# A change to a kernel

A Trainium2 kernel in raw Bass. Each change is traced through the code before it is run; then its result is given, and at the end why.

## The inputs

The reference program's inputs, by name, type and shape:

~~~text
L0_attn_x: float32 [1, 1024, 512]
L0_attn_wq_a: float32 [128, 512]
L0_attn_q_a_ln_w: float32 [128]
L0_attn_wq_b: float32 [4096, 128]
L0_attn_wkv_a: float32 [96, 512]
L0_attn_kv_a_ln_w: float32 [32]
L0_attn_wkv_b: float32 [6144, 32]
L0_attn_wo: float32 [512, 4096]
L0_ffn_gate_w: int32 [1376, 512]
L0_ffn_gate_s: float32 [1]
L0_ffn_up_w: int32 [1376, 512]
L0_ffn_up_s: float32 [1]
L0_ffn_down_w: int32 [512, 1376]
L0_ffn_down_s: float32 [1]
L0_c: float32 [1, 512]
L0_wmod: float32 [512, 3072]
~~~

## The kernel

This version passes the check below. Parts that the changes do not touch are left out, as marked.

~~~python
import concourse.bass as bass
from concourse import mybir
from concourse.alu_op_type import AluOpType as ALU
from contextlib import ExitStack
import math
import numpy as np
F32 = mybir.dt.float32
F32R = mybir.dt.float32r
BF16 = mybir.dt.bfloat16
I32 = mybir.dt.int32
ACT = mybir.ActivationFunctionType
AX = mybir.AxisListType
P = 128
S, D, H = 1024, 512, 32
R, L, HALF = 128, 32, 32
NOPE, VD = 64, 128
I = 1376
G, HG = 8, 4
KR = 2 * HALF + L
KD = D // P
NS = S // P
QB = 512
# ... lines 23 to 27 left out
MASKED = -1e30
# ... lines 29 to 32 left out
ROWS = R + KR + 2 * HALF
KV = R + 2 * HALF
COLUMN_PARTS, ROW_PARTS = [1, 0, 4, 3], [2, 5]
def maxima_parts():
    parts = []
    for qt in range(NS):
        for lo in range(0, (qt + 1) * P, 512):
# ... lines 40 to 48 stand in the diff
def width(s):
    qb, kt = STEPS[s]
    return min(QB, (qb + 1) * QB - kt * P)
def units_of(s):
    return width(s) // P
def first_tile(s):
# ... lines 55 to 59 left out
DIAGONALS = [s for s in range(NSTEP) if first_tile(s) == STEPS[s][1]]
UNITS = [(s, i) for s in range(NSTEP) for i in range(units_of(s))]
NUNIT = len(UNITS)
VALUE_LAG, ADD_LAG = 3, 2
def due(n, lag):
    return [((n - lag) // NUNIT * -1, s) for s in range(NSTEP) if UNITS.index((s, units_of(s) - 1)) == (n - lag) % NUNIT]
# ... lines 66 to 71 left out
class Signals:
    def __init__(self, sem):
        self.c, self.crow, self.small, self.rope, self.tables, self.wa = (
            sem("c_loaded"), sem("c_rows_loaded"), sem("small_loaded"), sem("rope_loaded"), sem("tables_loaded"), sem("wa_loaded"))
        self.x = [sem(f"x_tile{st}") for st in range(NS)]
        self.wm = [sem(f"wmod{n}_loaded") for n in range(6)]
        self.w, self.xr, self.wv = sem("weights_loaded"), sem("x_reloaded"), sem("wv_loaded")
        self.wo = [sem("wo_even_loaded"), sem("wo_odd_loaded")]
        self.const, self.one, self.silu, self.silur, self.scb = (
            sem("constants"), sem("bias_row"), sem("silu_c"), sem("silu_rows"), sem("scb"))
        self.lnq, self.bias = sem("lnq_scaled"), sem("projection_bias")
        self.m, self.mc = sem("bias_products"), sem("mod_columns")
        self.mv, self.sq, self.rs, self.xn = sem("moments"), sem("roots"), sem("rstd"), sem("x_normal")
        self.wah, self.wal = sem("wa_high"), sem("wa_low")
        self.tr, self.hi, self.lo = sem("h_turned"), sem("h_high"), sem("h_low")
        self.pj, self.ss, self.rt, self.inv = sem("projected"), sem("squares"), sem("rms_roots"), sem("rms_inverse")
        self.cr, self.kr, self.t2 = sem("latents_read"), sem("key_made"), sem("latents_turned")
# ... lines 89 to 98 stand in the diff
        self.o, self.rd, self.no = sem("values_copied"), sem("sums_inverted"), sem("values_normal")
        self.mh, self.gt = sem("fold_high"), sem("gate_floor")
        self.ah, self.al, self.y, self.yr, self.yg = (
            sem("attn_high"), sem("attn_low"), sem("products"), sem("products_gated"), sem("residual"))
        self.mv2, self.sq2, self.rs2, self.xn2 = sem("moments2"), sem("roots2"), sem("rstd2"), sem("x_normal2")
        self.tr2, self.full2, self.hi2, self.lo2 = sem("h2_turned"), sem("h2_full"), sem("h2_high"), sem("h2_low")
        self.fw = [sem("ffn_even_loaded"), sem("ffn_odd_loaded")]
        self.fh, self.fl, self.fdh, self.fdl = sem("ffn_high"), sem("ffn_low"), sem("down_high"), sem("down_low")
        self.fg, self.fu, self.fsg, self.fhid = sem("gate"), sem("up"), sem("silu_gate"), sem("hidden")
        self.hh, self.hl = sem("hidden_high"), sem("hidden_low")
        self.y2, self.yr2, self.ot = sem("down"), sem("down_gated"), sem("out_tile")
        self.st = [sem("stored_even"), sem("stored_odd")]
class Memory:
    def __init__(self, nc):
        self.nc = nc
        self.at = 16512
        take = self.take
        self.ident = take("ident", [P, P])
        self.ones = take("ones", [P, L])
        self.gate_a = take("gate_a", [P, D])
        self.gate_b = take("gate_b", [P, D])
        self.lnq = take("lnq", [P, 1])
        self.cT = take("cT", [P, KD])
        self.silu_c = take("silu_c", [P, KD])
# ... lines 123 to 132 stand in the diff
        self.rstd = take("rstd", [P, NS])
        queries = self.at
        self.Q = take("Q", [P, 2, 2, NQB, HG, QB], F32R)
        self.TQ = take("TQ", [P, 3, 2, S], F32R)
        wide = self.at
        self.wide = take("wide", [P, NC, S])
        rest = self.at
        self.KH = take("KH", [P, S], F32R)
        self.KL = take("KL", [P, S], F32R)
        self.V = take("V", [P, NS, L])
        late = self.at
        self.QNH = take("QNH", [P, S], F32R)
        self.QNL = take("QNL", [P, S], F32R)
        self.sin = take("sin", [P, S])
        self.cos = take("cos", [P, S])
        big = self.at
        self.PR = take("PR", [P, 3, HG, QB])
# ... lines 150 to 160 stand in the diff
        folded_end = self.at
        self.NM = take("NM", [HG * NS, P], F32R)
# ... lines 163 to 168 stand in the diff
        self.WAL = take("WAL", [P, KD, ROWS], F32R)
        self.bias = take("bias", [1, 2, ROWS], F32R)
        self.oner = take("oner", [1, P], F32R)
        self.rope_k = take("rope_k", [P, NS, 2, 2 * HALF])
        self.lnkv = take("lnkv", [P, L])
        self.squares = take("squares", [P, 2, R + L])
# ... lines 175 to 178 left out
        self.key = take("key", [P, 2, KR])
        low_early = take("low_early", [P, NS // 2, KD, P], F32R)
        assert self.at <= rest
        self.at = big + 4 * 2 * HG * QB
        low_late = take("low_late", [P, NS // 2, KD, P], F32R)
        self.hL = [low_early[:, st] for st in range(NS // 2)] + [low_late[:, st] for st in range(NS // 2)]
        self.at = queries + 4 * 2 * S * HG
        self.x = take("x_in", [P, NS, D])
        self.hH = take("hH", [P, NS, KD, P], F32R)
        assert self.at <= queries + 4 * 4 * S * HG
# ... lines 189 to 195 stand in the diff
        self.WI = take("WI", [P, 2, 2, KD, P], I32)
        self.DI = take("DI", [P, 2, D], I32)
        self.at = big
        self.AH = take("AH", [P, 2, G, P], F32R)
        self.AL = take("AL", [P, 2, G, P], F32R)
        self.Y = take("Y", [P, 2, D])
        self.xn2 = take("xn2", [P, 2, D])
        self.full2 = take("full2", [P, 2, KD, P])
        self.at = big
        self.DH = take("DH", [P, NCH, D], F32R)
        self.DL = take("DL", [P, NCH, D], F32R)
        self.at = rest
        self.Y2 = take("Y2", [P, 2, D])
        self.OT = take("OT", [P, 2, D])
        assert self.at <= late
        self.x1 = self.TQ[:, 0:2].bitcast(F32).rearrange("p b l (n d) -> p (b l n) d", d=D)
        self.wo_slot = self.TQ[:, 2].bitcast(F32)
        self.MH = self.Q[:, 0, 0].rearrange("p f h q -> p (f h) q")
        self.ML = self.Q[:, 0, 1].rearrange("p f h q -> p (f h) q")
        self.h2H, self.h2L = [self.Q[:, 1, hl].rearrange("p f h q -> p (f h q)").rearrange("p (k s) -> p k s", s=S)
                              for hl in range(2)]
        self.attn = self.wide[:, 0:G, :]
        self.SUM = [self.wide[:, G:G + 2, :].rearrange("p c (h q) -> p (c h) q", q=QB), self.PR[:, 2]]
        self.scb = self.RD[:].rearrange("p (k n) -> p k n", k=KD)
# ... lines 220 to 226 stand in the diff
        self.hid_rest = self.wo_slot[:, 1, :]
        self.HH, self.HL = [[self.hidden_part(hl, b) for b in range(2)] for hl in range(2)]
    def take(self, name, shape, dt=F32):
        size = 2 if dt == BF16 else 4
        for n in shape[1:]:
            size *= n
        offset = self.at
        self.at += (size + 31) // 32 * 32
        assert self.at <= 229344, name
        return self.nc.alloc_sbuf_tensor_at(name, shape, dt, offset=offset)
    def hidden_part(self, hl, b):
        whole = self.Q[:, b, hl].rearrange("p f h q -> p (f h q)")
        lo = whole.shape[1] // 2 if b == 0 else 0
        return whole[:, lo:lo + NCH * P].rearrange("p (c n) -> p c n", n=P)
    def key_parts(self, b):
        return self.key[:, b].rearrange("p (n c) -> p c n", c=3)
    def slot(self, s):
        qb, kt = STEPS[s]
        return self.SUM[qb] if kt == 0 else self.PR[:, ADDS.index(s) % 2]
    def out_of(self, g, qb):
        return self.attn[:, g, qb * QB:(qb + 1) * QB]
QUERY_PLACES = [(0.10, ("w", 0), 0.5), (0.105, ("w", 1), 0.15), (0.11, ("w", 2), 0.15), (0.26, ("even", 0), 1.2),
                (0.29, ("odd", 0), 1.2), (0.34, ("lat", 0), 1.3), (0.38, ("split", 0), 0.0),
# ... lines 250 to 262 stand in the diff
        places += group_places(w, [(0.06 + 0.1 * m, ("fold", m), 1.3) for m in range(G)])
        places += group_places(w, [(0.3 + 0.3 * n, ("gate", n), 2.5) for n in range(2)])
        places += group_places(w, [(0.38 + 0.06 * (KD * n + d), ("mod", 2 + n, d), 0.6) for n in range(2) for d in range(KD)])
    else:
        places += group_places(w + 1, maxima_places(0.04, 0.78))
        if w < G - 2:
            places += group_places(w + 2, QUERY_PLACES)
    if w > 0:
        places += [(0.15, ("den", w - 1, 1), 0.7), (0.16, ("inv", w - 1, 1), 0.8), (0.24, ("norm", w - 1, 1), 0.0)]
    places += [(0.42, ("den", w, 0), 0.7), (0.43, ("inv", w, 0), 0.8), (0.50, ("norm", w, 0), 0.0)]
    places.sort(key=lambda x: x[0])
    table = []
    free = 0.0
    for n in range(NUNIT):
        place = (n + 1) / NUNIT
        for ago, s in SUMS[n]:
            if s in ADDS:
                free = max(free, place) + (HG * width(s) / 960 + 0.07) / WINDOW_US
        names = []
        while places and (n == NUNIT - 1 or max(places[0][0], free - SLACK) <= place):
            _, name, busy = places.pop(0)
            names.append(name)
            free = max(free, place) + busy / WINDOW_US
# ... lines 286 to 302 left out
TURN = side_turns()
DEN0 = {w: TURN[("den", w, 0)] for w in range(G)}
DEN1 = {w: TURN[("den", w, 1)] for w in range(G)}
def bank_of(turn):
    return 5 + turn % 3
def freed(key):
    return TURN[key] // 3 + 1
def sp_program(nc, t, out, M, S_):
    sp = nc.sync
    def wait_free(engine, key):
        engine.wait_ge(S_.free[TURN[key] % 3], freed(key))
    def load_columns(n):
        sp.dma_start(M.mod_c[n], t["wmod_c"][n]).then_inc(S_.wm[n], 16)
    def load_rows(n):
        sp.wait_ge(S_.mc, n + 1)
        sp.dma_start(M.mod_r[n], t["wmod_r"][n]).then_inc(S_.wm[4 + n], 16)
    def load_weights(g):
        if g > 0:
            sp.wait_ge(S_.wl, g)
        sp.dma_start(M.WP[:], t["wq_pe"][g]).then_inc(S_.w, 16)
        sp.dma_start(M.WN[:].rearrange("p h r -> p (h r)"), t["wq_nope"][g]).then_inc(S_.w, 16)
        sp.dma_start(M.WK[:].rearrange("p h r -> p (h r)"), t["wk"][g]).then_inc(S_.w, 16)
    def send_queries(g, hf):
        cols = slice(hf * QB, hf * QB + QB)
        sp.wait_ge(S_.tl, 2 * g + hf + 1)
        if g > 1:
            sp.wait_ge(S_.sc, NEXP * (g - 2) + (FIRST_EXP[4] if hf == 0 else NEXP))
        for h in range(HG):
            sp.dma_start(M.Q[0:KR, g % 2, :, hf, h, :].bitcast(F32),
                         M.TQ[h * L:(h + 1) * L, :, :, cols].bitcast(F32)).then_inc(S_.q[hf][h], 16)
    def send_maxima(g):
        wait_free(sp, ("rows", g))
        sp.dma_start(M.Q[KR:KR + 1, g % 2, 0].rearrange("p f h (n q) -> p (f h n) q", q=P).bitcast(F32),
                     M.NM[:].bitcast(F32)).then_inc(S_.nd, 16)
    def load_wo(m):
        if m >= 2:
            sp.wait_ge(S_.side, TURN[("fold", G - 1, m - 2)] + 1)
        sp.dma_start(M.WO[m % 2], t["wo"][m].rearrange("p (h d) -> p h d", h=HG)).then_inc(S_.wo[m % 2], 16)
    def load_chunk(ch):
        b, m = ch % 2, P if ch < NC else IT
        for k, name in ((0, "gate_w"), (1, "up_w")):
            sp.dma_start(M.WI[:, b, k, :, 0:m], t[name][:, :, ch * P:ch * P + m]).then_inc(S_.fw[b], 16)
        sp.dma_start(M.DI[0:m, b, :], t["down_w"][ch * P:ch * P + m, :]).then_inc(S_.fw[b], 16)
    xt = t["x"].rearrange("(n p) d -> p n d", p=P)
    sp.dma_start(M.cT[:], t["c"]).then_inc(S_.c, 16)
    sp.dma_start(M.c_rows[:], t["c_rows"]).then_inc(S_.crow, 16)
    load_columns(0)
    for st in range(NS):
        sp.dma_start(M.x[:, st, :], xt[:, st, :]).then_inc(S_.x[st], 16)
        if st == 0:
            load_columns(1)
            sp.dma_start(M.WA[:], t["wa"]).then_inc(S_.wa, 16)
        if st == 2:
            sp.dma_start(M.rope_k[:], t["rope_k"]).then_inc(S_.rope, 16)
            for dst, name in ((M.lnkv, "lnkv"), (M.lnq, "lnq"), (M.ffn_s, "ffn_s")):
                sp.dma_start(dst[:], t[name]).then_inc(S_.small, 16)
    load_weights(0)
    sp.dma_start(M.cos[:], t["cos"]).then_inc(S_.tables, 16)
    sp.dma_start(M.sin[:], t["sin"]).then_inc(S_.tables, 16)
# ... lines 362 to 364 left out
    sp.wait_ge(S_.one, 1)
# ... lines 366 to 369 left out
    for w in range(G):
# ... lines 371 to 373 left out
            send_queries(w + 1, 1)
        if w < G - 2:
            send_queries(w + 2, 0)
        if w == G - 2:
            for hf in range(2):
# ... lines 379 to 385 stand in the diff
            load_columns(3)
        if w < G - 1:
            send_maxima(w + 1)
    for m in range(2, G):
        load_wo(m)
    sp.wait_ge(S_.mc, 2 + 2 * KD)
    load_chunk(0)
    load_chunk(1)
    for ch in range(2, NCH):
        sp.wait_ge(S_.fl, ch - 1)
        sp.wait_ge(S_.fdl, ch - 1)
        load_chunk(ch)
    for st in range(NS):
        sp.wait_ge(S_.ot, st + 1)
        sp.dma_start(out[st * P:(st + 1) * P, :], M.OT[:, st % 2]).then_inc(S_.st[st % 2], 16)
    sp.wait_ge(S_.nd, 16 * G)
    for b in range(2):
        sp.wait_ge(S_.st[b], 16 * NS // 2)
def pe_program(nc, M, PS, S_):
# ... lines 405 to 417 left out
    def turn_inputs(st):
        b = st % 2
        pe.wait_ge(S_.xn, st + 1)
        if st >= 2:
            pe.wait_ge(S_.lo, st - 1)
# ... lines 423 to 425 left out
    def project_inputs(st):
# ... lines 427 to 431 left out
        pe.wait_ge(S_.lo, st + 1)
# ... lines 433 to 442 left out
    def turn_latents(st):
        b = st % 2
        half = PS[:, 4, :]
# ... lines 446 to 449 left out
        pe.transpose(half[0:KR, P:2 * P], M.key[:, b, :], M.ident[:]).then_inc(S_.t2, 1)
    def side_bank(turn):
        if turn >= 3:
            pe.wait_ge(S_.free[turn % 3], turn // 3)
        return PS[:, bank_of(turn), :]
    def fold_nope(g, i):
        bank = side_bank(TURN[("w", g, i)])
        pe.wait_ge(S_.w, 48 * (g + 1))
        for h in ((0, 1), (2,), (3,))[i]:
            ins = pe.matmul(bank[:, h * L:(h + 1) * L], M.WN[:, h, :], M.WK[:, h, :], start=True, stop=True)
        ins.then_inc(S_.side, 1)
    def project_queries(kind, g, hf):
        block = ("even", "odd", "lat").index(kind)
        cols = slice(hf * 512, hf * 512 + 512)
        bank = side_bank(TURN[(kind, g, hf)])
        pe.wait_ge(S_.wl, g + 1)
        if g == 0:
            pe.wait_ge(S_.ql, NS // 2 * (hf + 1))
        for k, (w, q) in enumerate(((M.WH, M.QNH), (M.WL, M.QNH), (M.WH, M.QNL))):
            ins = pe.matmul(bank, w[:, block * P:(block + 1) * P], q[:, cols], start=(k == 0), stop=(k == 2))
        ins.then_inc(S_.side, 1)
# ... lines 471 to 490 stand in the diff
        for h in range(HG):
            ins = pe.matmul(bank[h * L:(h + 1) * L, :], M.ones[:], M.SUM[qb][:, h, :], start=True, stop=True)
        ins.then_inc(S_.side, 1)
    def fold_values(m):
        bank = side_bank(TURN[("fold", G - 1, m)])
        pe.wait_ge(S_.wv, 16)
        pe.wait_ge(S_.wo[m % 2], 16 * (m // 2 + 1))
        for h in range(HG):
            ins = pe.matmul(bank[h * L:(h + 1) * L, :], M.WV[:, m, h, :], M.WO[m % 2][:, h, :], start=True, stop=True)
        ins.then_inc(S_.side, 1)
    def side(key):
        kind, g = key[0:2]
        if kind == "w":
            fold_nope(g, key[2])
        elif kind in ("even", "odd", "lat"):
# ... lines 506 to 512 left out
        elif kind == "modrow":
            mod_rows(key[2], side_bank(TURN[key])).then_inc(S_.side, 1)
# ... lines 515 to 517 left out
        for _ in range(times):
            pe.matmul(PS[:, 3, :], M.maskb[:], M.identb[:].unsqueeze(1).broadcast_to([P, HG, P]), start=True, stop=True)
    def scores(w, s, i):
        qb, kt = STEPS[s]
        e = FIRST_EXP[s] + i // 2
        turn = NEXP * w + e
        if i % 2 == 0 and turn >= 2:
            pe.wait_ge(S_.p, turn - 1)
        if s == 0 and i == 0:
            pe.wait_ge(S_.nd, 16 * (w + 1))
# ... lines 528 to 530 left out
        dst = PS[:, 2 * (turn % 2) + i % 2, :]
        diagonal = i == 0 and s in DIAGONALS
        pe.matmul(dst, M.KH[0:KR + 1, ks], M.Q[0:KR + 1, w % 2, 0, qb, :, qs], start=True, stop=False)
        pe.matmul(dst, M.KL[0:KR, ks], M.Q[0:KR, w % 2, 0, qb, :, qs], start=False, stop=False)
        ins = pe.matmul(dst, M.KH[0:KR, ks], M.Q[0:KR, w % 2, 1, qb, :, qs], start=False, stop=not diagonal)
# ... lines 536 to 539 left out
    def values(w, s):
# ... lines 541 to 545 left out
        for h in range(HG):
            ins = pe.matmul(PS[h * L:(h + 1) * L, 4, QB - wd:QB], M.V[:, kt, :], M.slot(s)[:, h, 0:wd],
# ... lines 548 to 553 left out
    for st in range(NS + 1):
        if st < NS:
            project_inputs(st)
        if st + 2 < NS:
            turn_inputs(st + 2)
        if st > 0:
            turn_latents(st - 1)
        for key in INPUT_STEPS.get(st, ()):
# ... lines 562 to 568 stand in the diff
        if key == ("part", 0, 0):
            keep_busy(8)
        side(key)
        if key[0] == "part" and key[2] % 2 == 1:
            keep_busy(1)
    keep_busy(10)
    for w in range(G):
        for n, (s, i) in enumerate(UNITS):
# ... lines 577 to 580 left out
            for name in TABLES[w][n]:
                side(name)
# ... lines 583 to 602 left out
    for b in range(3):
        pe.wait_ge(S_.free[b], (len(TURN) + 2 - b) // 3)
# ... lines 605 to 613 left out
        for w, hf in ((0, 0), (1, 0), (0, 1), (1, 1)) if ch == 0 else ((0, 0), (0, 1), (1, 0), (1, 1)):
# ... lines 615 to 643 left out
def act_program(nc, t, M, PS, S_):
# ... lines 645 to 663 left out
    def h_high(st):
        act.wait_ge(S_.tr, st + 1)
        act.activation(M.hH[:, st].rearrange("p k n -> p (k n)"), PS[:, st % 2, :], ACT.Copy).then_inc(S_.hi, 1)
    def roots(st):
        b = st % 2
        bank = PS[:, 2 + b, :]
# ... lines 670 to 672 left out
        act.activation(M.squares[:, b, 0:R], bank[:, 0:R], ACT.Square, scale=R ** -0.5,
                       accum_out=M.ms[:, b, 0:1]).then_inc(S_.ss, 1)
        act.activation(M.squares[:, b, R:], bank[:, KV:KV + L], ACT.Square, scale=L ** -0.5,
# ... lines 676 to 678 left out
    def latents_high(st):
        b = st % 2
        cols = slice(st * P, (st + 1) * P)
        half = PS[:, 4, :]
        act.wait_ge(S_.t2, st + 1)
        act.activation(M.QNH[:, cols], half[:, 0:P], ACT.Copy)
        act.activation(M.KH[0:KR, cols], half[0:KR, P:2 * P], ACT.Copy).then_inc(S_.qh, 1)
    def weights_high(g):
        act.wait_ge(S_.wf, g + 1)
# ... lines 688 to 722 stand in the diff
        turn = NEXP * w + e
        act.wait_ge(S_.sc, turn + 1)
        if i == 0 and kt == 0:
            if w > 0:
                act.wait_ge(S_.side, (DEN0, DEN1)[qb][w - 1] + 1)
        elif i == 0:
            j = ADDS.index(s)
# ... lines 730 to 736 left out
    def empty(w, qb):
        act.wait_ge(S_.pv, NSTEP * w + (4 if qb == 0 else NSTEP))
        act.activation(M.out_of(w, qb), PS[:, 4, :], ACT.Copy).then_inc(S_.o, 1)
# ... lines 740 to 758 left out
        for key in INPUT_STEPS.get(st, ()):
            side(key)
    for key in FIRST_QUERIES[1] + FIRST_MAXIMA:
# ... lines 762 to 773 left out
    def attn_high(st):
# ... lines 775 to 777 left out
        act.activation(M.AH[:, st % 2], M.attn[:, :, st * P:(st + 1) * P], ACT.Copy).then_inc(S_.ah, 1)
# ... lines 779 to 801 left out
    def chunk_high(ch):
# ... lines 803 to 806 left out
        act.activation(M.FH[:, b, :, :, 0:m], M.WI[:, b, :, :, 0:m], ACT.Copy).then_inc(S_.fh, 1)
    def down_high(ch):
        m = P if ch < NC else IT
        act.activation(M.DH[0:m, ch, :], M.DI[0:m, ch % 2, :], ACT.Copy).then_inc(S_.fdh, 1)
# ... lines 811 to 817 left out
    def hidden_high(st, rest):
        b = st % 2
        if not rest:
            if st >= 2:
                act.wait_ge(S_.y2, st - 1)
            act.activation(M.HH[b][:, 0:NC, :], M.wide[:, :, st * P:(st + 1) * P], ACT.Copy).then_inc(S_.hh, 1)
        else:
            act.activation(M.HH[b][0:IT, NC, :], M.hid_rest[0:IT, st * P:(st + 1) * P], ACT.Copy).then_inc(S_.hh, 1)
# ... lines 826 to 848 left out
def dve_program(nc, M, PS, S_):
    dve = nc.vector
    def moments(st):
# ... lines 852 to 855 left out
    def inverse_root(st):
# ... lines 857 to 859 left out
        dve.tensor_scalar(M.shift[:, st:st + 1], M.mv[:, st, 0:1], M.rstd[:, st:st + 1], -1.0, ALU.mult,
                          ALU.mult).then_inc(S_.rs, 1)
# ... lines 862 to 880 left out
    def shift_split():
# ... lines 882 to 884 left out
        dve.tensor_tensor(M.bias[:, 1, :], PS[0:1, 5, 0:ROWS], M.bias[:, 0, :].bitcast(F32), ALU.subtract).then_inc(S_.bias, 1)
    def h_low(st):
        dve.wait_ge(S_.hi, st + 1)
        dve.tensor_tensor(M.hL[st].rearrange("p k n -> p (k n)"), PS[:, st % 2, :],
                          M.hH[:, st].rearrange("p k n -> p (k n)").bitcast(F32), ALU.subtract).then_inc(S_.lo, 1)
    def scale(st):
        b = st % 2
        bank = PS[:, 2 + b, :]
# ... lines 893 to 901 left out
        dve.scalar_tensor_tensor(out=M.key_parts(b)[:, 2], in0=bank[:, KV:KV + L], scalar=M.rms[:, b, 1:2],
                                 in1=M.lnkv[:], op0=ALU.mult, op1=ALU.mult).then_inc(S_.cr, 1)
    def latents_low(st):
        b = st % 2
        cols = slice(st * P, (st + 1) * P)
        half = PS[:, 4, :]
        dve.wait_ge(S_.qh, st + 1)
        dve.tensor_tensor(M.QNL[:, cols], half[:, 0:P], M.QNH[:, cols].bitcast(F32), ALU.subtract)
        dve.tensor_tensor(M.KL[0:KR, cols], half[0:KR, P:2 * P], M.KH[0:KR, cols].bitcast(F32),
                          ALU.subtract).then_inc(S_.ql, 1)
    def weights_folded(g, i):
        turn = TURN[("w", g, i)]
        h0, h1 = ((0, 2), (2, 3), (3, 4))[i]
        if i == 0:
# ... lines 916 to 920 left out
            dve.tensor_scalar(M.WF[:, 0:2 * P], M.WP[:], M.lnq[:], None, ALU.mult).then_inc(S_.wf, 1)
        dve.wait_ge(S_.side, turn + 1)
        dve.tensor_scalar(M.WF[:, 2 * P + h0 * L:2 * P + h1 * L], PS[:, bank_of(turn), h0 * L:h1 * L], M.lnq[:], None,
                          ALU.mult).then_inc(S_.free[turn % 3], 1)
    def even(g, hf):
        turn = TURN[("even", g, hf)]
        cols = slice(hf * 512, hf * 512 + 512)
# ... lines 928 to 934 stand in the diff
        turn = TURN[("odd", g, hf)]
        cols = slice(hf * 512, hf * 512 + 512)
        dve.wait_ge(S_.side, turn + 1)
        dve.tensor_tensor(M.RT[:, 1, :], PS[:, bank_of(turn), :], M.sin[:, cols], ALU.mult)
        dve.tensor_tensor(M.RT[:, 2, :], PS[:, bank_of(turn), :], M.cos[:, cols], ALU.mult).then_inc(S_.free[turn % 3], 1)
# ... lines 940 to 957 stand in the diff
    def split_low_first(hf):
# ... lines 959 to 977 stand in the diff
        if g > 0:
            dve.wait_ge(S_.nd, 16 * g)
        dve.tensor_copy(M.NM[:], PS[0:HG * NS, bank_of(turn), 0:P]).then_inc(S_.free[turn % 3], 1)
    def gate_copied(key):
        turn = TURN[key]
        dve.wait_ge(S_.side, turn + 1)
        dve.tensor_copy((M.gate_a, M.gate_b)[key[2]][:], PS[:, bank_of(turn), :]).then_inc(S_.free[turn % 3], 1)
    def sums_copied(w, qb):
        turn = (DEN0, DEN1)[qb][w]
        dve.wait_ge(S_.side, turn + 1)
        if 2 * w + qb > 0:
            dve.wait_ge(S_.no, 2 * w + qb)
        dve.transpose(M.RD[:], PS[:, bank_of(turn), :]).then_inc(S_.free[turn % 3], 1)
    def invert(w, qb):
        half = 2 * w + qb
        dve.wait_ge(S_.free[(DEN0, DEN1)[qb][w] % 3], freed(("den", w, qb)))
        dve.reciprocal(M.inverse[:], M.RD[:].rearrange("p (n l) -> p n l", l=L)[:, :, 0]).then_inc(S_.rd, 1)
        dve.wait_ge(S_.rd, 2 * half + 1)
        dve.transpose(M.RD[:].rearrange("p (n l) -> p n l", l=L),
                      M.inverse[:].unsqueeze(2).broadcast_to([P, QB // L, L])).then_inc(S_.rd, 1)
    def fold_copied(m):
        turn = TURN[("fold", G - 1, m)]
        dve.wait_ge(S_.side, turn + 1)
        if m == 0:
            dve.wait_ge(S_.sc, NEXP * (G - 1))
        dve.tensor_copy(M.MH[:, m, :], PS[:, bank_of(turn), :]).then_inc(S_.mh, 1)
        dve.wait_ge(S_.mh, m + 1)
        dve.tensor_tensor(M.ML[:, m, :], PS[:, bank_of(turn), :], M.MH[:, m, :].bitcast(F32),
                          ALU.subtract).then_inc(S_.free[turn % 3], 1)
    def floor_gate(n):
        gate = (M.gate_a, M.gate_b)[n]
        size, twice = M.floor[:, 0, :], M.floor[:, 1, :]
        dve.scalar_tensor_tensor(out=size, in0=gate[:], scalar=-1.0, in1=gate[:], op0=ALU.mult, op1=ALU.max).then_inc(S_.gt, 1)
        dve.tensor_scalar(twice, gate[:], 0.0, 2.0, ALU.is_ge, ALU.mult).then_inc(S_.gt, 1)
        dve.wait_ge(S_.gt, 4 * n + 2)
        dve.tensor_scalar(size, size, FLOOR, None, ALU.max).then_inc(S_.gt, 1)
        dve.wait_ge(S_.gt, 4 * n + 3)
        dve.scalar_tensor_tensor(out=gate[:], in0=twice, scalar=-1.0, in1=size, op0=ALU.add, op1=ALU.mult).then_inc(S_.gt, 1)
        dve.wait_ge(S_.gt, 4 * n + 4)
    def side(key):
# ... lines 1018 to 1033 stand in the diff
            rows_copied(g)
        elif kind == "mod":
            mod_late(key[2], key[3])
        elif kind == "modrow":
            gate_copied(key)
        elif kind == "den":
            sums_copied(g, key[2])
        elif kind == "inv":
            invert(g, key[2])
        elif kind == "fold":
            fold_copied(key[2])
        elif kind == "gate":
            floor_gate(key[2])
    def add(w, s):
# ... lines 1048 to 1056 left out
        dve.tensor_tensor(sums, sums, M.slot(s)[:, :, 0:wd], ALU.add).then_inc(S_.ad, 1)
# ... lines 1058 to 1060 left out
        ins = dve.tensor_scalar(M.scb[:, k, :].rearrange("p (n l) -> p n l", l=L),
                                M.ones[:].unsqueeze(1).broadcast_to([P, P // L, L]), M.silu_c[:, k:k + 1], None, ALU.mult)
# ... lines 1063 to 1075 left out
    for st in range(NS + 1):
# ... lines 1077 to 1089 left out
        if st == 1:
            dve.tensor_scalar(M.lnq[:], M.lnq[:], softmax_scale(), None, ALU.mult).then_inc(S_.lnq, 1)
        if st == NS - 3:
            dve.wait_ge(S_.tables, 32)
        for key in INPUT_STEPS.get(st, ()):
            side(key)
    for key in FIRST_QUERIES[1] + FIRST_MAXIMA:
# ... lines 1097 to 1106 left out
    def attn_low(st):
        dve.wait_ge(S_.ah, st + 1)
        dve.tensor_tensor(M.AL[:, st % 2], M.attn[:, :, st * P:(st + 1) * P], M.AH[:, st % 2].bitcast(F32),
                          ALU.subtract).then_inc(S_.al, 1)
    def gated(st):
# ... lines 1112 to 1115 left out
        dve.tensor_tensor(M.Y[:, b], PS[:, b, :], M.gate_a[:], ALU.mult).then_inc(S_.yr, 1)
    def normalise2(st):
# ... lines 1118 to 1127 left out
        dve.tensor_scalar(M.xn2[:, b, :], M.x1[:, st, :], M.mv[:, b, 0:1], M.rstd[:, b:b + 1],
                          ALU.subtract, ALU.mult).then_inc(S_.xn2, 1)
# ... lines 1130 to 1143 left out
    def chunk_low(ch):
        b, m = ch % 2, P if ch < NC else IT
        dve.wait_ge(S_.fh, ch + 1)
        dve.tensor_tensor(M.FL[:, b, :, :, 0:m], M.WI[:, b, :, :, 0:m], M.FH[:, b, :, :, 0:m].bitcast(F32),
                          ALU.subtract).then_inc(S_.fl, 1)
    def down_low(ch):
        m = P if ch < NC else IT
        dve.wait_ge(S_.fdh, ch + 1)
        dve.tensor_tensor(M.DL[0:m, ch, :], M.DI[0:m, ch % 2, :], M.DH[0:m, ch, :].bitcast(F32),
                          ALU.subtract).then_inc(S_.fdl, 1)
    def hidden(ch):
# ... lines 1155 to 1157 left out
        dve.scalar_tensor_tensor(
            out=M.wide[:, ch, :] if ch < NC else M.hid_rest[0:m, :],
            in0=PS[0:m, 4 * b + 2:4 * b + 4, :].rearrange("p b n -> p (b n)"), scalar=M.ffn_s[0:m, 1:2],
            in1=M.SG[0:m, :], op0=ALU.mult, op1=ALU.mult).then_inc(S_.fhid, 1)
    def hidden_low(st, rest):
        b = st % 2
        dve.wait_ge(S_.hh, 2 * st + 1 + rest)
        if not rest:
            dve.tensor_tensor(M.HL[b][:, 0:NC, :], M.wide[:, :, st * P:(st + 1) * P], M.HH[b][:, 0:NC, :].bitcast(F32),
                              ALU.subtract).then_inc(S_.hl, 1)
        else:
            dve.tensor_tensor(M.HL[b][0:IT, NC, :], M.hid_rest[0:IT, st * P:(st + 1) * P],
                              M.HH[b][0:IT, NC, :].bitcast(F32), ALU.subtract).then_inc(S_.hl, 1)
    def gated2(st):
# ... lines 1172 to 1175 left out
        dve.scalar_tensor_tensor(out=M.Y2[:, b], in0=PS[:, b, :], scalar=M.ffn_s[:, 2:3], in1=M.gate_b[:],
                                 op0=ALU.mult, op1=ALU.mult).then_inc(S_.yr2, 1)
# ... lines 1178 to 1196 left out
def pool_program(nc, M, S_):
    pool = nc.gpsimd
    pool.memset(M.ident[:], 0.0).then_inc(S_.const, 1)
# ... lines 1200 to 1203 left out
    pool.affine_select(out=M.ident[:], in_=M.ident[:], compare_op=ALU.not_equal, fill=1.0,
                       base=0, pattern=[[-1, P]], channel_multiplier=1).then_inc(S_.const, 1)
    pool.wait_ge(S_.const, 5)
    pool.memset(M.KH[KR:KR + 1, :].bitcast(F32), 1.0).then_inc(S_.one, 1)
    pool.wait_ge(S_.one, 1)
    pool.memset(M.oner[:].bitcast(F32), 1.0).then_inc(S_.one, 1)
# ... lines 1210 to 1221 stand in the diff
        pool.wait_ge(S_.cr, st + 1)
        pool.tensor_copy(M.V[:, st, :], M.key_parts(b)[:, 2])
        pool.tensor_tensor(M.key_parts(b)[:, 0:2], rot[:, 0], rot[:, 1], ALU.add).then_inc(S_.kr, 1)
    def weights_low(g):
# ... lines 1226 to 1260 stand in the diff
        pool.wait_ge(S_.rd, 2 * (2 * w + qb + 1))
        pool.tensor_tensor(M.out_of(w, qb), M.out_of(w, qb), M.RD[:], ALU.mult).then_inc(S_.no, 1)
    def side(key):
# ... lines 1264 to 1273 stand in the diff
            split_low(g, key[2])
        elif kind == "norm":
            normalise(g, key[2])
    for st in range(NS + 1):
        if st < NS:
# ... lines 1279 to 1281 left out
        for key in INPUT_STEPS.get(st, ()):
            side(key)
    for key in FIRST_QUERIES[1] + FIRST_MAXIMA:
        side(key)
    for w in range(G):
        for n in range(NUNIT):
            for name in TABLES[w][n]:
                side(name)
    normalise(G - 1, 1)
    pool.wait_ge(S_.xr, 16)
    for st in range(NS):
        pool.wait_ge(S_.yr, st + 1)
        pool.tensor_tensor(M.x1[:, st, :], M.x1[:, st, :], M.Y[:, st % 2], ALU.add).then_inc(S_.yg, 1)
        if st > 0:
            pool.wait_ge(S_.hi2, st)
            cols = slice((st - 1) * P, st * P)
            pool.tensor_tensor(M.h2L[:, :, cols], M.full2[:, (st - 1) % 2], M.h2H[:, :, cols].bitcast(F32),
                               ALU.subtract).then_inc(S_.lo2, 1)
    pool.wait_ge(S_.hi2, NS)
    cols = slice((NS - 1) * P, NS * P)
    pool.tensor_tensor(M.h2L[:, :, cols], M.full2[:, (NS - 1) % 2], M.h2H[:, :, cols].bitcast(F32),
                       ALU.subtract).then_inc(S_.lo2, 1)
    for st in range(NS):
# ... lines 1305 to 1308 left out
        pool.tensor_tensor(M.OT[:, b], M.x1[:, st, :], M.Y2[:, b], ALU.add).then_inc(S_.ot, 1)
def build(nc, t, out):
    with ExitStack() as top:
        S_ = Signals(lambda name: top.enter_context(nc.semaphore(name)))
        PS = top.enter_context(nc.psum_tensor("PS", [P, 8, 512], F32))
        M = Memory(nc)
# ... lines 1315 to 1320 left out
def rotary_tables():
    dim, base, factor, orig = 2 * HALF, 10000.0, 128.0, 1024
# ... lines 1323 to 1332 left out
def kernel(**inputs):
# ... lines 1334 to 1343 left out
    t = {
# ... lines 1345 to 1353 left out
        "cos": np.tile(cosT, (4, 1)),
        "sin": np.tile(sinT, (4, 1)),
# ... lines 1356 to 1376 left out
~~~

## The check

Each version is built for the chip and then run in the instruction-level simulator with its race detector on. The run must end, and the outputs must be finite and agree with the reference within bounds. A version can fail by a data race, a semaphore race, a deadlock, NaN or inf, wrong values, a read of memory that it has not written, or a refusal by the build. The simulator fills memory that was never written with NaN and refuses most reads of bytes that still belong to an earlier tile.

## Change 1, to the kernel above

~~~diff
--- before.py
+++ after.py
@@ -40,9 +40,15 @@
             w = min(512, (qt + 1) * P - lo)
             n = 512 // w
             parts += [(qt, lo, w, h, n) for h in range(0, HG, n)]
-    return sorted(parts, key=lambda part: (part[0] >= NS // 2, part[3] + part[4]))
+    return sorted(parts, key=lambda part: (part[0], -part[1], part[3]))
 PARTS = maxima_parts()
-HANDED = (1,)
+def is_diagonal(k):
+    qt, lo, w, _, _ = PARTS[k]
+    return lo + w == (qt + 1) * P
+def is_shared(k):
+    return is_diagonal(k) and PARTS[k][2] > P
+SHARED = [k for k in range(len(PARTS)) if is_shared(k)]
+LAST_PART = [max(k for k in range(len(PARTS)) if PARTS[k][0] == qt) for qt in range(NS)]
 def softmax_scale():
     m = 0.1 * math.log(128.0) + 1.0
     return (NOPE + 2 * HALF) ** -0.5 * m * m
@@ -89,10 +95,10 @@
         self.qh, self.ql = sem("latents_high"), sem("latents_low")
         self.wf, self.wh, self.wl = sem("w_folded"), sem("w_high"), sem("w_low")
         self.side, self.free = sem("side_filled"), [sem(f"side_bank{b}_free") for b in range(3)]
-        self.rp = sem("rotary_products")
+        self.dc, self.ds, self.dm = sem("diagonal_copied"), sem("diagonal_masked"), sem("diagonal_reduced")
         self.re, self.th, self.lh, self.tl = sem("rotated"), sem("rot_high"), sem("latent_high"), sem("rot_low")
         self.q = [[sem(f"q_half{hf}_sent{h}") for h in range(HG)] for hf in range(2)]
-        self.nm, self.nd = sem("maxima_joined"), sem("maxima_sent")
+        self.nj, self.nm, self.nd = sem("halves_joined"), sem("maxima_joined"), sem("maxima_sent")
         self.mask = sem("masks")
         self.sc, self.p, self.pv = sem("scores"), sem("weights"), sem("values")
         self.ad = sem("added")
@@ -123,10 +129,6 @@
         self.ffn_s = take("ffn_s", [P, 3])
         self.mod_col = take("mod_col", [P, 4, KD])
         self.eps = take("eps", [P, 2])
-        moments = self.at
-        self.NMa = take("NMa", [P, 2, HG, NS // 2])
-        self.NMb = take("NMb", [P, HG, NS // 2])
-        self.at = moments
         self.stats = take("stats", [P, NS, 6])
         self.shift = take("shift", [P, NS])
         self.mv = take("mv", [P, NS, 2])
@@ -150,11 +152,11 @@
         self.RD = take("RD", [P, QB])
         self.inverse = take("inverse", [P, QB // L])
         self.RT = take("RT", [P, 4, 512])
-        self.RE = take("RE", [P, 2, 512])
+        self.diag = take("diag", [P, 2, HG, P])
+        loaded = self.at
         self.WP = take("WP", [P, 2 * P])
         self.WN = take("WN", [NOPE, HG, R])
         self.WK = take("WK", [NOPE, HG, L])
-        folded = self.at
         self.WF = take("WF", [P, 3 * P])
         self.WH = take("WH", [P, 3 * P], F32R)
         self.WL = take("WL", [P, 3 * P], F32R)
@@ -163,6 +165,10 @@
         self.identb = take("identb", [P, P], BF16)
         self.maskb = take("maskb", [P, P], BF16)
         self.c_rows = take("c_rows", [P, D])
+        self.NMa = take("NMa", [P, 2, HG, NS // 2])
+        self.NMb = take("NMb", [P, HG, NS // 2])
+        self.NMd = take("NMd", [P, 2, HG, NS // 2])
+        self.NMj = take("NMj", [P, 2, HG, NS // 2])
         self.at = wide
         self.WA = take("WA", [P, KD, ROWS])
         self.WAH = take("WAH", [P, KD, ROWS], F32R)
@@ -189,7 +195,8 @@
         self.at = late
         late_mod = [take(f"late_mod{n}", [P, KD, D]) for n in range(2)]
         assert self.at <= big
-        self.at = folded
+        self.at = loaded
+        self.WVF = take("WV", [P, 2 * D])
         self.floor = take("floor", [P, 2, D])
         assert self.at <= folded_end
         self.at = late
@@ -220,7 +227,8 @@
         self.mod_c = [self.PR[:, 0], self.PR[:, 1], late_mod[0][:], late_mod[1][:]]
         self.mod_r = [self.PR[:, 0], self.PR[:, 1]]
         self.WO = [self.RT[:], self.wo_slot.rearrange("p l (n d) -> p (l n) d", d=D)]
-        self.WV = self.RE[:].rearrange("p a (g h l) -> p (a g) h l", h=HG, l=L)
+        self.WV = self.WVF[:].rearrange("p (g h l) -> p g h l", h=HG, l=L)
+        self.RE = self.RT[:, 0::3, :]
         self.FH, self.FL = [self.Q[:, 0, hl].rearrange("p f h q -> p (f h q)")
                             .rearrange("p (b w k m) -> p b w k m", b=2, w=2, k=KD) for hl in range(2)]
         self.SG = self.wo_slot[:, 0, :]
@@ -250,13 +258,24 @@
                 (0.47, ("even", 1), 1.2), (0.50, ("odd", 1), 1.2), (0.55, ("lat", 1), 1.3), (0.60, ("split", 1), 0.0)]
 WINDOW_US = 57.0
 SLACK = 0.04
+def reduce_cost(k):
+    _, _, w, _, n = PARTS[k]
+    left = w - P if is_diagonal(k) else w
+    return 0.14 + left * n / 960 if left else 0.0
 def maxima_places(begin, end):
-    cost = [0.14 + w * n / 960 for _, _, w, _, n in PARTS]
-    places = [(begin + (end - begin) * sum(cost[:k]) / sum(cost), ("part", k), cost[k]) for k in range(len(PARTS))]
-    return places + [(end + 0.02, ("join",), 0.1), (end + 0.07, ("rows",), 0.3)]
+    cost = [max(reduce_cost(k), 0.3) for k in range(len(PARTS))]
+    places = []
+    for k in range(len(PARTS)):
+        qt = PARTS[k][0]
+        place = begin + (end - begin) * sum(cost[:k]) / sum(cost)
+        if qt >= 2 and k == LAST_PART[qt - 1] + 1:
+            places.append((place, ("least", qt - 2), 0.65))
+        places.append((place, ("part", k), reduce_cost(k)))
+        if k in LAST_PART:
+            places.append((place, ("diag", qt), 0.0))
+    return places + [(end, ("least", NS - 2), 0.65), (end + 0.01, ("least", NS - 1), 0.65)] + [(end + 0.02, ("join",), 0.1), (end + 0.07, ("rows",), 0.3)]
 def group_places(g, places):
-    return [(place, (name[0], g) + name[1:], 0.0 if name[0] in ("even", "odd") and g in HANDED else busy)
-            for place, name, busy in places]
+    return [(place, (name[0], g) + name[1:], busy) for place, name, busy in places]
 def window_table(w):
     places = []
     if w == G - 1:
@@ -379,7 +398,7 @@
                 for h in range(HG):
                     sp.wait_ge(S_.q[hf][h], 16 * G)
             sp.dma_start(M.x1, t["x"].rearrange("(n p) d -> p n d", p=P)).then_inc(S_.xr, 16)
-            sp.dma_start(M.RE[:].rearrange("p a b -> p (a b)"), t["wv"]).then_inc(S_.wv, 16)
+            sp.dma_start(M.WVF[:], t["wv"]).then_inc(S_.wv, 16)
             load_wo(0)
             load_wo(1)
             load_columns(2)
@@ -471,20 +490,16 @@
     def maxima_part(g, k):
         qt, lo, w, h0, n = PARTS[k]
         bank = side_bank(TURN[("part", g, k)])
-        diagonal = (qt + 1) * P == lo + w
         qs = slice(qt % 4 * P, qt % 4 * P + P)
         for i in range(n):
             pe.wait_ge(S_.q[qt // 4][h0 + i], 16 * (g + 1))
             ins = pe.matmul(bank[:, i * w:(i + 1) * w], M.Q[0:KR, g % 2, 0, qt // 4, h0 + i, qs],
-                            M.KH[0:KR, lo:lo + w], start=(i == 0), stop=(i == n - 1 and not diagonal))
-        if diagonal:
-            corner = bank[:, 0:n * w].rearrange("p (h k) -> p h k", k=w)[:, :, w - P:]
-            ins = pe.matmul(corner, M.identb[:], M.maskb[:].unsqueeze(1).broadcast_to([P, n, P]), start=False, stop=True)
+                            M.KH[0:KR, lo:lo + w], start=(i == 0), stop=(i == n - 1))
         ins.then_inc(S_.side, 1)
     def maxima_rows(g):
         bank = side_bank(TURN[("rows", g)])
         pe.wait_ge(S_.nm, g + 1)
-        pe.transpose(bank[0:HG * NS, 0:P], M.NMa[:].rearrange("p f h n -> p (f h n)"), M.ident[:]).then_inc(S_.side, 1)
+        pe.transpose(bank[0:HG * NS, 0:P], M.NMj[:].rearrange("p f h n -> p (f h n)"), M.ident[:]).then_inc(S_.side, 1)
     def denominator(w, qb):
         bank = side_bank((DEN0, DEN1)[qb][w])
         pe.wait_ge(S_.ad, NADD * w + (3 if qb == 0 else NADD))
@@ -562,7 +577,7 @@
             side(key)
     for key in FIRST_QUERIES[1]:
         side(key)
-    pe.wait_ge(S_.mask, 4)
+    pe.wait_ge(S_.mask, 6)
     pe.wait_ge(S_.one, 1)
     pe.wait_ge(S_.cr, NS)
     for key in FIRST_MAXIMA:
@@ -688,35 +703,30 @@
         for i in range(3):
             act.wait_ge(S_.free[TURN[("w", g, i)] % 3], freed(("w", g, i)))
         act.activation(M.WH[:], M.WF[:], ACT.Copy).then_inc(S_.wh, 1)
-    def queries_copied(kind, g, hf):
-        turn = TURN[(kind, g, hf)]
+    def diagonal_copied(g, k):
+        qt, lo, w, h0, n = PARTS[k]
+        turn = TURN[("part", g, k)]
+        done = NS * g + qt - 1
         act.wait_ge(S_.side, turn + 1)
-        act.wait_ge(S_.re, 2 * (2 * g + hf))
-        act.activation(M.RT[:, ("even", "odd").index(kind), :], PS[:, bank_of(turn), :], ACT.Copy).then_inc(
-            S_.free[turn % 3], 1)
-    def latent_high(g, hf):
-        turn = TURN[("lat", g, hf)]
-        cols = slice(hf * 512, hf * 512 + 512)
-        for h in range(HG):
-            act.wait_ge(S_.q[hf][h], 16 * g)
-        act.wait_ge(S_.side, turn + 1)
-        act.activation(M.TQ[:, 2, 0, cols], PS[:, bank_of(turn), :], ACT.Copy).then_inc(S_.lh, 1)
+        if done > 0:
+            act.wait_ge(S_.dm, done)
+        corner = PS[:, bank_of(turn), 0:n * w].rearrange("p (h k) -> p h k", k=w)[:, :, w - P:]
+        act.activation(M.diag[:, qt % 2, h0:h0 + n, :], corner, ACT.Copy).then_inc(
+            S_.dc if is_shared(k) else S_.free[turn % 3], 1)
     def split_high(g, hf):
         cols = slice(hf * 512, hf * 512 + 512)
         if g > 0:
             for h in range(HG):
                 act.wait_ge(S_.q[hf][h], 16 * g)
         act.wait_ge(S_.re, 2 * (2 * g + hf) + 2)
-        act.activation(M.TQ[:, 0:2, 0, cols], M.RE[:], ACT.Copy).then_inc(S_.th, 1)
+        act.activation(M.TQ[:, 0:2, 0, cols], M.RE, ACT.Copy).then_inc(S_.th, 1)
     def side(key):
         if key[0] == "w" and key[2] == 2:
             weights_high(key[1])
-        elif key[0] in ("even", "odd") and key[1] in HANDED:
-            queries_copied(key[0], key[1], key[2])
-        elif key[0] == "lat" and key[1] in HANDED:
-            latent_high(key[1], key[2])
         elif key[0] == "split":
             split_high(key[1], key[2])
+        elif key[0] == "part" and is_diagonal(key[2]):
+            diagonal_copied(key[1], key[2])
     def exponentials(w, e):
         s, i, n = EXPS[e]
         qb, kt = STEPS[s]
@@ -928,7 +938,7 @@
         half = 2 * g + hf
         dve.wait_ge(S_.side, turn + 1)
         if half > 0:
-            dve.wait_ge(S_.re, 2 * half)
+            dve.wait_ge(S_.tl, half)
         dve.tensor_tensor(M.RT[:, 0, :], PS[:, bank_of(turn), :], M.cos[:, cols], ALU.mult)
         dve.tensor_tensor(M.RT[:, 3, :], PS[:, bank_of(turn), :], M.sin[:, cols], ALU.mult).then_inc(S_.free[turn % 3], 1)
     def odd(g, hf):
@@ -940,18 +950,16 @@
         if (g, hf) == (0, 1):
             for kind in ("even", "odd"):
                 dve.wait_ge(S_.free[TURN[(kind, g, hf)] % 3], freed((kind, g, hf)))
-            dve.wait_ge(S_.tl, 1)
-            dve.tensor_tensor(M.RE[:, 0, :], M.RT[:, 0, :], M.RT[:, 1, :], ALU.subtract).then_inc(S_.re, 1)
-            dve.tensor_tensor(M.RE[:, 1, :], M.RT[:, 2, :], M.RT[:, 3, :], ALU.add).then_inc(S_.re, 1)
+            dve.tensor_tensor(M.RT[:, 0, :], M.RT[:, 0, :], M.RT[:, 1, :], ALU.subtract).then_inc(S_.re, 1)
+            dve.tensor_tensor(M.RT[:, 3, :], M.RT[:, 2, :], M.RT[:, 3, :], ALU.add).then_inc(S_.re, 1)
     def latent(g, hf):
         turn = TURN[("lat", g, hf)]
         cols = slice(hf * 512, hf * 512 + 512)
-        if g not in HANDED:
-            if g > 0:
-                for h in range(HG):
-                    dve.wait_ge(S_.q[hf][h], 16 * g)
-            dve.wait_ge(S_.side, turn + 1)
-            dve.tensor_copy(M.TQ[:, 2, 0, cols], PS[:, bank_of(turn), :]).then_inc(S_.lh, 1)
+        if g > 0:
+            for h in range(HG):
+                dve.wait_ge(S_.q[hf][h], 16 * g)
+        dve.wait_ge(S_.side, turn + 1)
+        dve.tensor_copy(M.TQ[:, 2, 0, cols], PS[:, bank_of(turn), :]).then_inc(S_.lh, 1)
         dve.wait_ge(S_.lh, 2 * g + hf + 1)
         dve.tensor_tensor(M.TQ[:, 2, 1, cols], PS[:, bank_of(turn), :], M.TQ[:, 2, 0, cols].bitcast(F32),
                           ALU.subtract).then_inc(S_.free[turn % 3], 1)
@@ -959,19 +967,32 @@
         cols = slice(hf * 512, hf * 512 + 512)
         dve.wait_ge(S_.free[TURN[("lat", 0, hf)] % 3], freed(("lat", 0, hf)))
         dve.wait_ge(S_.th, hf + 1)
-        dve.tensor_tensor(M.TQ[:, 0:2, 1, cols], M.RE[:], M.TQ[:, 0:2, 0, cols].bitcast(F32),
+        dve.tensor_tensor(M.TQ[:, 0:2, 1, cols], M.RE, M.TQ[:, 0:2, 0, cols].bitcast(F32),
                           ALU.subtract).then_inc(S_.tl, 1)
     def part_reduced(g, k):
         qt, lo, w, h0, n = PARTS[k]
         turn = TURN[("part", g, k)]
+        left = w
+        if is_shared(k):
+            dve.wait_ge(S_.dc, len(SHARED) * g + SHARED.index(k) + 1)
+            left = w - P
         dst = M.NMb[:, h0:h0 + n, qt % 4] if lo > 0 else M.NMa[:, qt // 4, h0:h0 + n, qt % 4]
         dve.wait_ge(S_.side, turn + 1)
-        dve.tensor_reduce(dst, PS[:, bank_of(turn), 0:n * w].rearrange("p (h k) -> p h k", k=w), axis=AX.X, op=ALU.max,
-                          negate=True).then_inc(S_.free[turn % 3], 1)
+        dve.tensor_reduce(dst, PS[:, bank_of(turn), 0:n * w].rearrange("p (h k) -> p h k", k=w)[:, :, 0:left], axis=AX.X,
+                          op=ALU.max, negate=True).then_inc(S_.free[turn % 3], 1)
+    def diagonal_reduced(g, qt):
+        dve.wait_ge(S_.ds, NS * g + qt + 1)
+        dve.tensor_reduce(M.NMd[:, qt // 4, :, qt % 4], M.diag[:, qt % 2], axis=AX.X, op=ALU.max,
+                          negate=True).then_inc(S_.dm, 1)
     def join(g):
         for k in (len(PARTS) - 3, len(PARTS) - 2, len(PARTS) - 1):
             dve.wait_ge(S_.free[TURN[("part", g, k)] % 3], freed(("part", g, k)))
-        dve.tensor_tensor(M.NMa[:, 1], M.NMa[:, 1], M.NMb[:], ALU.min).then_inc(S_.nm, 1)
+        dve.tensor_tensor(M.NMa[:, 1], M.NMa[:, 1], M.NMb[:], ALU.min).then_inc(S_.nj, 1)
+        dve.wait_ge(S_.nj, g + 1)
+        dve.wait_ge(S_.dm, NS * (g + 1))
+        if g > 0:
+            dve.wait_ge(S_.side, TURN[("rows", g - 1)] + 1)
+        dve.tensor_tensor(M.NMj[:], M.NMa[:], M.NMd[:], ALU.min).then_inc(S_.nm, 1)
     def rows_copied(g):
         turn = TURN[("rows", g)]
         dve.wait_ge(S_.side, turn + 1)
@@ -1018,16 +1039,18 @@
         kind, g = key[0:2]
         if kind == "w":
             weights_folded(g, key[2])
-        elif kind == "even" and g not in HANDED:
+        elif kind == "even":
             even(g, key[2])
-        elif kind == "odd" and g not in HANDED:
+        elif kind == "odd":
             odd(g, key[2])
         elif kind == "lat":
             latent(g, key[2])
         elif kind == "split" and (g, key[2]) == (0, 1):
             split_low_first(key[2])
-        elif kind == "part":
+        elif kind == "part" and (is_shared(key[2]) or not is_diagonal(key[2])):
             part_reduced(g, key[2])
+        elif kind == "least":
+            diagonal_reduced(g, key[2])
         elif kind == "join":
             join(g)
         elif kind == "rows":
@@ -1210,12 +1233,14 @@
     pool.wait_ge(S_.one, 2)
     pool.memset(M.identb[:], 0.0).then_inc(S_.mask, 1)
     pool.memset(M.maskb[:], 0.0).then_inc(S_.mask, 1)
+    pool.memset(M.NMa[:], -MASKED).then_inc(S_.mask, 1)
+    pool.memset(M.NMb[:], -MASKED).then_inc(S_.mask, 1)
     pool.wait_ge(S_.mask, 2)
     pool.affine_select(out=M.identb[:], in_=M.identb[:], compare_op=ALU.not_equal, fill=1.0, base=0,
                        pattern=[[-1, P]], channel_multiplier=1).then_inc(S_.mask, 1)
     pool.affine_select(out=M.maskb[:], in_=M.maskb[:], compare_op=ALU.is_ge, fill=MASKED, base=0,
                        pattern=[[-1, P]], channel_multiplier=1).then_inc(S_.mask, 1)
-    pool.wait_ge(S_.mask, 4)
+    pool.wait_ge(S_.mask, 6)
     def keys(st):
         b = st % 2
         rot = M.rot[:, b].rearrange("p r (c n) -> p r c n", c=2)
@@ -1226,35 +1251,25 @@
         pool.wait_ge(S_.wh, g + 1)
         pool.tensor_tensor(M.WL[:], M.WF[:], M.WH[:].bitcast(F32), ALU.subtract).then_inc(S_.wl, 1)
     def rotate(g, hf):
-        half = 2 * g + hf
         for kind in ("even", "odd"):
             pool.wait_ge(S_.free[TURN[(kind, g, hf)] % 3], freed((kind, g, hf)))
-        pool.wait_ge(S_.tl, half)
-        pool.tensor_tensor(M.RE[:, 0, :], M.RT[:, 0, :], M.RT[:, 1, :], ALU.subtract).then_inc(S_.re, 1)
-        pool.tensor_tensor(M.RE[:, 1, :], M.RT[:, 2, :], M.RT[:, 3, :], ALU.add).then_inc(S_.re, 1)
-    def rotate_even(g, hf):
-        cols = slice(hf * 512, hf * 512 + 512)
-        half = 2 * (g - 1) + hf
-        pool.wait_ge(S_.free[TURN[("even", g, hf)] % 3], freed(("even", g, hf)))
-        pool.tensor_tensor(M.RT[:, 3, :], M.RT[:, 0, :], M.sin[:, cols], ALU.mult).then_inc(S_.rp, 1)
-        pool.wait_ge(S_.rp, 4 * half + 1)
-        pool.tensor_tensor(M.RT[:, 0, :], M.RT[:, 0, :], M.cos[:, cols], ALU.mult).then_inc(S_.rp, 1)
-    def rotate_odd(g, hf):
-        cols = slice(hf * 512, hf * 512 + 512)
-        half = 2 * (g - 1) + hf
-        pool.wait_ge(S_.free[TURN[("odd", g, hf)] % 3], freed(("odd", g, hf)))
-        pool.tensor_tensor(M.RT[:, 2, :], M.RT[:, 1, :], M.cos[:, cols], ALU.mult).then_inc(S_.rp, 1)
-        pool.wait_ge(S_.rp, 4 * half + 3)
-        pool.tensor_tensor(M.RT[:, 1, :], M.RT[:, 1, :], M.sin[:, cols], ALU.mult).then_inc(S_.rp, 1)
-        pool.wait_ge(S_.rp, 4 * half + 4)
-        pool.wait_ge(S_.tl, 2 * g + hf)
-        pool.tensor_tensor(M.RE[:, 0, :], M.RT[:, 0, :], M.RT[:, 1, :], ALU.subtract).then_inc(S_.re, 1)
-        pool.tensor_tensor(M.RE[:, 1, :], M.RT[:, 2, :], M.RT[:, 3, :], ALU.add).then_inc(S_.re, 1)
+        pool.tensor_tensor(M.RT[:, 0, :], M.RT[:, 0, :], M.RT[:, 1, :], ALU.subtract).then_inc(S_.re, 1)
+        pool.tensor_tensor(M.RT[:, 3, :], M.RT[:, 2, :], M.RT[:, 3, :], ALU.add).then_inc(S_.re, 1)
+    def diagonal(g, qt):
+        tile = M.diag[:, qt % 2]
+        for k in range(len(PARTS)):
+            if PARTS[k][0] == qt and is_diagonal(k) and not is_shared(k):
+                pool.wait_ge(S_.free[TURN[("part", g, k)] % 3], freed(("part", g, k)))
+        shared = [i for i, k in enumerate(SHARED) if PARTS[k][0] == qt]
+        if shared:
+            pool.wait_ge(S_.dc, len(SHARED) * g + shared[-1] + 1)
+        pool.affine_select(out=tile, in_=tile, compare_op=ALU.is_ge, fill=MASKED, base=0, pattern=[[0, HG], [-1, P]],
+                           channel_multiplier=1).then_inc(S_.ds, 1)
     def split_low(g, hf):
         cols = slice(hf * 512, hf * 512 + 512)
         pool.wait_ge(S_.free[TURN[("lat", g, hf)] % 3], freed(("lat", g, hf)))
         pool.wait_ge(S_.th, 2 * g + hf + 1)
-        pool.tensor_tensor(M.TQ[:, 0:2, 1, cols], M.RE[:], M.TQ[:, 0:2, 0, cols].bitcast(F32),
+        pool.tensor_tensor(M.TQ[:, 0:2, 1, cols], M.RE, M.TQ[:, 0:2, 0, cols].bitcast(F32),
                            ALU.subtract).then_inc(S_.tl, 1)
     def normalise(w, qb):
         pool.wait_ge(S_.o, 2 * w + qb + 1)
@@ -1264,10 +1279,8 @@
         kind, g = key[0:2]
         if kind == "w" and key[2] == 2:
             weights_low(g)
-        elif kind == "even" and g in HANDED:
-            rotate_even(g, key[2])
-        elif kind == "odd" and g in HANDED:
-            rotate_odd(g, key[2])
+        elif kind == "diag":
+            diagonal(g, key[2])
         elif kind == "odd" and (g, key[2]) != (0, 1):
             rotate(g, key[2])
         elif kind == "split" and (g, key[2]) != (0, 1):
~~~

### Trace

1. Diff, hunk by hunk.
- `PARTS` is re-sorted by (qt, -lo, h). `is_diagonal`, `is_shared`, `SHARED` and `LAST_PART` are new, and `HANDED` goes.
- Semaphores: `rp` goes; `dc`, `ds`, `dm` and `nj` come.
- `NMa`/`NMb` leave the union with `stats`. `NMd` and `NMj` are added, `diag` takes RE's place, `RE` becomes `RT[:, 0::3, :]`, and `WV` becomes `WVF` at `loaded`, with `floor` behind it.
- Tables gain `("diag", qt)` and `("least", qt)` and new costs.
- SP loads `wv` into `WVF`.
- PE drops the mask matmul, transposes `NMj` and waits for `mask` 6.
- ACT copies diagonal corners and loses the group 1 query work.
- DVE: `even` waits `tl`, `part_reduced` is narrowed, `diagonal_reduced` is new, and `join` has a second step.
- Pool gets two memsets, an in-place `rotate` and `diagonal`.

2. Space, in bytes, since the region is near 229344. 16512 plus ident 512, ones 128, gates 4096, three 32s, ffn_s 32, mod_col 64, eps 32, stats 192, shift 32, mv 64 and rstd 32 gives 21792.
Q 65536 gives 87328, TQ 24576 gives 111904, and wide (NC = 10) 40960 gives 152864. KH, KL and V 9216 give 162080, QNH/QNL/sin/cos 16384 give `big` = 178464, and PR gives 203040. RD 2048, inverse 64, RT 8192 and diag 4096 give `loaded` = 217440.
WP 1024, WN 2048, WK 512 and three of 1536 give `folded_end` = 225632. NM, identb, maskb and c_rows (512+256+256+2048) give 228704. The four NM arrays (128+64+128+128) give 229152, which fits with 192 bytes left. `WVF` + `floor` = 8192 ends exactly at 225632, so that assert holds too.

3. `WVF` covers WP, WN, WK and the first 512 bytes of WF. Is anything of group 7 still reading them? The load in window 6 follows `sp.wait_ge(S_.q[hf][h], 16 * G)`. Those sends follow `tl`, which follows `lat`, which follows `pe.wait_ge(S_.wl, g + 1)`. `wl` comes after Pool read WF, and WF was made from WP and the fold of WN and WK. `floor` starts 4096 bytes in, over WF's tail, WH and WL. DVE writes it in window 7, after waiting on `side` for the last `lat`. DL later covers WVF, and its writer, DVE, had waited for every fold's `side`.

4. `RE` inside `RT`: step 3 over four rows gives rows 0 and 3, shape [P, 2, 512], matching `TQ[:, 0:2, 0, cols]`. `rotate` writes row 0 from rows 0 and 1, and row 3 from rows 2 and 3; neither destroys an input of the other. Can DVE overwrite before the split has read? Half 1: `dve.wait_ge(S_.tl, half)` needs `tl` 1, raised by `split_low(0, 0)` after `th` 1. Half 2 needs 2, half 15 needs 15. `odd` writes rows 1 and 2 behind `even` on the same queue. `load_wo(0)` fills RT only after the q waits.
The removed `tl` waits in `rotate` and in `odd` for (0, 1) follow from this one. The increments of `tl` and `re` by DVE and Pool stay chained through it. The exact order of `INPUT_STEPS` and `FIRST_QUERIES` is left out; the printed order of `QUERY_PLACES` puts split 0 before even 1.

5. Parts by hand. qt0: w=128, n=4, not shared. qt1: w=256, two shared. qt2: w=384, four. qt3: w=512, four. qt4: lo=512, w=128, n=4, not shared, then four full. qt5: 2+4. qt6: 4+4. qt7: 4+4. That is 38 parts, with SHARED = 2+4+4+2+4+4 = 20.
Without the mask matmul, the group opens with `start=(i == 0)`. The later pieces fall on columns whose bits were just cleared, so they overwrite, which the Trainium skill's page on PSUM describes.

6. Bank ownership: could ACT and DVE read one bank together, which the PSUM page calls a collision even for two reads? For shared parts DVE waits `dc >= 20*g + index + 1`. Group 0 first: 1; its last: 20; group 7 last: 160. ACT raises `dc` in the same part order, and DVE alone frees the bank. For qt0 and the lo=512 part of qt4 DVE skips the part and ACT frees. Every turn thus has one `free` increment, and turn t's fill waits for t-3's, so increments from two engines cannot swap.

7. `diag` slots: ACT waits `dm >= 8g+qt-1`. qt=2, g=0: 1, the reduction of qt0. qt=7, g=0: 6, that of qt5. g=1, qt=0: 7, that of qt6; qt=1: 8. The tables place `least` qt-2 just before the first part of qt, at an equal place where a stable sort keeps the order, and `diag` qt after that qt's last part. So least 5 precedes the qt7 parts. Pool waits for the own `free` at qt0 and qt4, and for the last shared `dc` otherwise: qt1 needs 2, qt7 needs 20. DVE waits `ds` 8g+qt+1. No wait points at a later key, so no cycle shows.
`side_turns` and the source of `FIRST_MAXIMA` are left out. The verdict cannot use how they treat the new kinds, but a list that excluded kinds by name would be a danger.

8. Could the changed table push `den(w-1,1)` past the exponentials of qb 1, kt 0, which wait for it? That step starts at unit 10, place 0.306. `den` is due at 0.15, where listed DVE work (0.8 of weights, about 3 of parts, 1.3 of `least`, some adds) stays below 8.5 µs. Even with a small backlog it lands before unit 10. Whole-window work comes to about 52 of 57 µs.

9. Values and initialisation. `NMa` for qt0 and `NMb` for qt4 are never reduced into. The memsets give +1e30, neutral under `min`. PE waits `mask` 6 before the first part, and DVE writes or reads `NMa` after `side`, so the memset is ordered before.
`NMd` gets all eight columns, and `join` waits `dm >= 8*(g+1)`. The first `min` in `join` is followed by `dve.wait_ge(S_.nj, g + 1)`, which covers the same-engine read-after-write the VectorE page warns of. `NMj` is rewritten only after `TURN[("rows", g - 1)] + 1`.
The affine value is p - j, kept where non-negative: causal, with step 0 over heads. Narrowed columns 0 to w-P plus the corner cover the whole part.

10. Does `pool.wait_ge(S_.mask, 2)` after four memsets still mean identb and maskb? They are issued first. The GPSIMD page lets cores run ahead, yet each core takes instructions in turn and completion needs all eight, so the first two increments belong to them. Selects bring the count to 6, which both later waits name. A wait on `mask` in unprinted lines cannot be judged.

11. Operands: ACT reads PSUM and writes SBUF as fp32. Pool's changed instructions touch `diag`, `RT`, `TQ`, `NMa` and `NMb`, all in SBUF. `diagonal_reduced` has [P, 4] from [P, 4, 128]. Net three more semaphores is small.

12. Weighing: no printed line gives a fault. The riskiest new access is ACT's write into `diag[:, qt % 2]`, closed by `act.wait_ge(S_.dm, done)`; next is RT's reuse, closed by `dve.wait_ge(S_.tl, half)`. What remains is the unprinted handling of the new keys, which would show as a hang. The forecast is a pass.

Verdict before the run: it passes the check (chance of passing: 82 in 100).

### Result

The version passed the check. It also gave the right result on a Trainium2 chip.

## Why change 1 passed

A near version deadlocked:

~~~text
DeadlockException: Deadlock detected!
simulate(): machine quiescent with 7 timeline(s) still parked — deadlock:
  Core 0: DVE waits for ACT, ACT waits for DVE.
  Core 0: DVE is stuck at I-2657 (EventSemaphore, just before kernel.py:979): diagonal_copied (Sem159) is 2 and must be >= 3. ACT I-530 (Activation, kernel.py:712) would add 1, but ACT is stuck at it; 157 more instructions would add to it.
  Core 0: ACT is stuck at I-530 (Activation, kernel.py:712): diagonal_reduced (Sem161) is 0 and must be >= 1. DVE I-2663 (TensorReduce, kernel.py:983) would add 1, but comes 4 instructions after I-2657, where DVE is stuck; 63 more instructions would add to it.
[cut]
~~~

From that version to this one:

~~~diff
--- before.py
+++ after.py
@@ -267,10 +267,12 @@
     places = []
     for k in range(len(PARTS)):
+        qt = PARTS[k][0]
         place = begin + (end - begin) * sum(cost[:k]) / sum(cost)
+        if qt >= 2 and k == LAST_PART[qt - 1] + 1:
+            places.append((place, ("least", qt - 2), 0.65))
         places.append((place, ("part", k), reduce_cost(k)))
         if k in LAST_PART:
-            places.append((place, ("diag", PARTS[k][0]), 0.0))
-            places.append((min(place + 0.06, end + 0.01), ("least", PARTS[k][0]), 0.65))
-    return places + [(end + 0.02, ("join",), 0.1), (end + 0.07, ("rows",), 0.3)]
+            places.append((place, ("diag", qt), 0.0))
+    return places + [(end, ("least", NS - 2), 0.65), (end + 0.01, ("least", NS - 1), 0.65)] + [(end + 0.02, ("join",), 0.1), (end + 0.07, ("rows",), 0.3)]
 def group_places(g, places):
     return [(place, (name[0], g) + name[1:], busy) for place, name, busy in places]
~~~

The riskiest place is the two-slot `diag`. ACT writes `M.diag[:, qt % 2, ...]` only after `act.wait_ge(S_.dm, done)`, with `done = NS * g + qt - 1`. So DVE must issue `least` for qt - 2 before it blocks on a shared part of qt. The table line `if qt >= 2 and k == LAST_PART[qt - 1] + 1:` ensures this: it adds `("least", qt - 2)` at the same place as the first part of qt, ahead of it, and the stable sort keeps that order.

The near version placed `least` by distance, `place + 0.06`. Its message fits the first parts of qt 2, group 0. `part_reduced` waits `dc >= 3`, SHARED index 2, which is part 3. The copy that would raise it waits `dm >= 1`, the reduction of qt 0. That reduction, I-2663, stands behind the blocked wait I-2657 on DVE. Each engine waits for the other. The totals agree: 2 + 1 + 157 = 160 copies, and 1 + 63 = 64 reductions.

The deciding rule comes from the code and the message. A wait at the head of an in-order queue must not depend on an instruction behind it in that same queue. How `FIRST_MAXIMA` is built is not printed; that it follows the table order is likely, and the message agrees.

The trace in hindsight. Step 7 decided it: it ran the `dm` waits (1, 6, 7, 8) and saw that `least` qt - 2 precedes the parts of qt, which is exactly what the near version lacked. 

Recounted and agreed: 38 parts, 20 shared, 229152 bytes with 192 left, unit 10 at 0.306, about 52 µs of work, and net three semaphores. The near message supports the 160 and 64 totals.

The result settles the doubts of step 7 about unseen `side_turns` and `FIRST_MAXIMA`, of step 10 about unprinted waits on `mask`, and of step 4 about `INPUT_STEPS`. Step 8 rested on estimated costs, and on unprinted step order; the run shows no hang there.

To carry over. When a change hands data between two engines through a small ring of slots in both directions, check in each engine's issue order that the instruction freeing a slot comes before any wait that depends on that slot's next fill; a placement by estimated time does not guarantee it.
